# A change to a kernel

A Trainium2 kernel in raw Bass. Each change is traced through the code before it is run; then its result is given, and at the end why.

## The inputs

From the reference program:

~~~python
kernel_name = 'mk_gnn_preln_d1_gnn_r8_4cb004'
~~~

The reference program's inputs, by name, type and shape:

~~~text
x: float32 [6250, 96]
src: int32 [100000]
dst: int32 [100000]
edge_attr_4: float32 [100000, 4]
L0_gnn_W_node: float32 [96, 96]
L0_gnn_b_node: float32 [96]
L0_gnn_g_node: float32 [96]
L0_gnn_beta_node: float32 [96]
L0_gnn_W_edge: float32 [4, 96]
L0_gnn_b_edge: float32 [96]
L0_gnn_g_edge: float32 [96]
L0_gnn_beta_edge: float32 [96]
L0_gnn_W_msg: float32 [288, 96]
L0_gnn_b_msg: float32 [96]
L0_gnn_g_msg: float32 [96]
L0_gnn_beta_msg: float32 [96]
~~~

## The kernel

This version passes the check below. Parts that the changes do not touch are left out, as marked.

~~~python
import concourse.bass as bass
from concourse import mybir
from contextlib import ExitStack
N, E, C, EF = 6250, 100000, 96, 4
P = 128
TILE = P
TPG = 4
GROUP = TPG * TILE
NG = -(-E // GROUP)
NTILES = NG * TPG
LAST_EDGES = E - (NG - 1) * GROUP
LAST_TILES = -(-LAST_EDGES // TILE)
LAST_ROWS = LAST_EDGES - (LAST_TILES - 1) * TILE
EP = NG * GROUP
WIN = 96
NB = -(-(N + WIN) // P)
NP = NB * P
NQ = -(-NB // 4)
EPS = 1e-5
# ... lines 20 to 25 stand in the diff
RAW = 12
# ... lines 27 to 32 left out
GEN_WINS = -(-N // WIN)
M1 = C + 1
RAMP_AT = P
# ... lines 36 to 56 stand in the diff
        def sem(name):
            return ctx.enter_context(nc.semaphore(name))
        ring = sb("ring", [P, RING * TPG * C])
# ... lines 60 to 66 left out
        h_t, agg = big_a[:, :], big_a[0:M1, :]
        big_b = sb("big_b", [P, N])
        node_t, edge_f = big_b[0:C, :], big_b[:, 0:SPLIT_F]
# ... lines 70 to 115 stand in the diff
        consts_in = sem("consts_in")
        we_in = sem("we_in")
        dst_in = sem("dst_in")
        src_first = sem("src_first")
# ... lines 120 to 126 stand in the diff
        z_ready = sem("z_ready")
# ... lines 128 to 142 left out
        agg_zeroed = sem("agg_zeroed")
# ... lines 144 to 146 left out
        bad_ready = sem("bad_ready")
        bad_counted = sem("bad_counted")
        flag_ready = sem("flag_ready")
# ... lines 150 to 154 left out
        p1_x = [sem(f"p1_x{k}") for k in range(4)]
# ... lines 156 to 158 left out
        main_ready = sem("main_ready")
        gather_done = [sem(f"gather_done{k}") for k in range(4)]
        gathered = sem("gathered")
        x_main = [sem(f"x_main{k}") for k in range(2)]
# ... lines 163 to 179 stand in the diff
        gen_rows = sem("gen_rows")
# ... lines 181 to 183 left out
        gen_sum = sem("gen_sum")
# ... lines 185 to 196 stand in the diff
        out_made = sem("out_made")
# ... lines 198 to 202 left out
        def at(i, j):
            return i + j // BODY, j % BODY
        def num(i, j):
            return i * BODY + j
        def exists(i, j):
            return not isinstance(i, int) or 0 <= num(i, j) < NG
        def wait(eng, s, value):
            if not isinstance(value, int) or value > 0:
                eng.wait_ge(s, value)
        def tiles(i, j):
            return LAST_TILES if isinstance(i, int) and num(i, j) == NG - 1 else TPG
# ... lines 214 to 264 left out
        def _(sp):
# ... lines 266 to 268 left out
            sp.dma_start(src_idx[:, 0:RAW * TPG], src_cols[:, 0:RAW * TPG]).then_inc(src_first, 16)
            for c in range(NB // LN_CHUNK):
                b0 = c * LN_CHUNK
# ... lines 272 to 279 stand in the diff
                sp.dma_start(p_table[512 * q:512 * q + 128 * quad(q), :].rearrange("(b p) c -> p b c", p=P),
                             zn[:, 4 * q:4 * q + quad(q), :]).then_inc(p_stored, 16)
            for s, name in enumerate(("hi", "mid", "lo")):
                sp.wait_ge(split_step, 2 * s + 1)
                for k, (part, _) in enumerate(STACK):
# ... lines 285 to 296 stand in the diff
                        sp.dma_start(q_table[512 * q:512 * q + 128 * quad(q), :].rearrange("(b p) c -> p b c", p=P),
# ... lines 298 to 302 left out
            load_p1(P1_LOOPS, P1_TAIL)
# ... lines 304 to 320 stand in the diff
                def fast(i):
                    for j in range(BODY):
# ... lines 323 to 340 stand in the diff
                sp.wait_ge(out_ready, q + 1)
                sp.dma_start(out_t[:, 512 * q:512 * q + nodes(q)], node_t[:, 512 * q:512 * q + nodes(q)]).then_inc(
# ... lines 343 to 345 left out
        def _(pool):
# ... lines 347 to 350 left out
            def row_gather(tile, table, idx, done):
                nc.gpsimd.indirect_dma_start(
                    out=ring[:, tile * C:(tile + 1) * C], out_offset=None, in_=table,
                    in_offset=bass.IndirectOffsetOnAxis(ap=idx, axis=0)).then_inc(done, 16)
# ... lines 355 to 362 left out
            with pool.If(outside < 1):
                for g in range(RAW, NG + AHEAD):
# ... lines 365 to 372 left out
                    if h >= RAW:
                        pool.wait_ge(gather_done[h % 4], 64 * ((h - RAW) // 4) + 16 * tiles(0, h))
                        pool.sem_inc(gathered, 1)
            with pool.Else():
                pool.wait_ge(q_stored, 16 * NQ)
                pool.wait_ge(p_kept, NQ + RAW)
                with pool.Fori(0, NG) as g:
                    pool.wait_ge(gen_turn, g + 1)
                    pool.wait_ge(gen_dst, g * 32 + 32)
# ... lines 382 to 395 stand in the diff
            def keep_p(q):
                act.wait_ge(p_made, q + 1)
                nc.scalar.copy(rows_of(q).rearrange("p b c -> p (b c)"), pc[:, q % 2, 0:C * quad(q)]).then_inc(p_kept, 1)
            def split(s):
                act.wait_ge(split_step, 2 * s) if s else act.wait_ge(edge_in, 16)
                nc.scalar.copy(splits[:, s, :], edge_f).then_inc(split_step, 1)
# ... lines 402 to 408 left out
            def ln_root(c):
                _, b0, n = ln_blocks(c)
# ... lines 411 to 413 left out
            for c in range(N_LN):
                rows, b0, n = ln_blocks(c)
                act.wait_ge(z_scales, c + 1)
                for b in range(ln_by_act(c)):
                    last = nc.scalar.activation(rows[:, b, :], rows[:, b, :], ACT.Identity,
                                                bias=ln_shift[:, b0 + b:b0 + b + 1],
                                                scale=ln_rstd[:, b0 + b:b0 + b + 1])
                last.then_inc(z_by_act, 1)
# ... lines 422 to 429 left out
            split(1)
# ... lines 431 to 440 stand in the diff
            def p1_unit(i, k):
                u = i * 4 + k
                act.wait_ge(p1_lin, u + 1)
                wait(act, p1_stat, u - 1)
                nc.scalar.activation(r_sb[0:C, k % 2, :], (pa, pb)[k % 2][0:C, :, :].rearrange("c a b -> c (a b)"),
                                     ACT.Relu).then_inc(p1_relu, 1)
# ... lines 447 to 465 left out
            nc.scalar.sqrt(sc[:, 4:6], sc[:, 2:4]).then_inc(sqrt_done, 1)
            act.wait_ge(flag_ready, 1)
            outside = act.value_load(flag[0:1, 0:1], min_val=0, max_val=2 * P)
            act.wait_ge(main_ready, 1)
            with act.If(outside < 1):
                def keep_edges(i, j):
                    i, j = at(i, j)
                    if not exists(i, j):
                        return
# ... lines 475 to 496 stand in the diff
                def fast(i):
                    for j in range(BODY):
# ... lines 499 to 501 left out
            with act.Else():
                with act.Fori(0, NG) as g:
# ... lines 504 to 513 stand in the diff
        def _(pe):
            pe.wait_ge(consts_in, 16)
            def turn(q):
# ... lines 517 to 520 left out
                wait(pe, h_kept, q - 1 if q < NQ else q)
                for b in range(quad(q)):
                    last = nc.tensor.transpose(turned(q)[:, 128 * b:128 * b + 128], rows_of(q)[:, b, :], ident[:, :])
                last.then_inc(z_turned, 1)
            def table(q, w, made):
                for b in range(quad(q)):
                    last = nc.tensor.matmul(pc[:, q % 2, C * b:C * b + C], h_of(q)[:, 128 * b:128 * b + 128], w[:, :],
                                            start=True, stop=True)
                last.then_inc(made, 1)
            turn(0)
            pe.wait_ge(h_zeroed, 16)
            for q in range(NQ):
# ... lines 533 to 535 left out
                wait(pe, p_kept, q - 1)
# ... lines 537 to 543 stand in the diff
            def p1_unit(i, k):
                u = i * 4 + k
# ... lines 546 to 552 stand in the diff
                    turn(q)
# ... lines 554 to 558 left out
                for q in p1_quads(i, k):
                    wait(pe, q_kept, q - 1)
# ... lines 561 to 570 left out
            def keep_clock(n):
                for _ in range(n):
                    nc.tensor.matmul(pa[:, 1, :], ident_b[:, :], xs[:, 1, 0:GROUP], start=True, stop=True)
            pe.wait_ge(flag_ready, 1)
            outside = pe.value_load(flag[0:1, 0:1], min_val=0, max_val=2 * P)
            pe.wait_ge(main_ready, 1)
            with pe.If(outside < 1):
                def edges(i, j):
# ... lines 579 to 581 left out
                    g, n = num(i, j), tiles(i, j)
# ... lines 583 to 612 stand in the diff
                    pe.wait_ge(msg_relu, g + 1)
# ... lines 614 to 620 stand in the diff
                edges(0, 1)
                products(0, 0)
                def fast(i):
                    for j in range(BODY):
                        edges(i, j + 2)
                        products(i, j + 1)
                        if isinstance(i, int) and num(i, j) >= NG - 2:
# ... lines 628 to 663 stand in the diff
                                 start=True, stop=True).then_inc(out_made, 1)
        @block.vector
        def _(dve):
            steps = [0]
            def link(ins):
                steps[0] += 1
# ... lines 670 to 682 stand in the diff
                if c < N_LN:
# ... lines 684 to 686 left out
                for b in range(n):
                    last = V.bn_stats(ln_st[:, b0 + b, :], rows[:, b, :])
# ... lines 689 to 697 left out
            def ln_apply(c):
# ... lines 699 to 705 left out
                for b in range(ln_by_act(c), n):
                    last = V.tensor_scalar(rows[:, b, :], rows[:, b, :], ln_mean[:, b0 + b:b0 + b + 1],
# ... lines 708 to 720 left out
            V.tensor_copy(ident_b[:, :], ident[:, :])
            link(V.tensor_copy(we_split[:, 0, :], we5[:, :]))
            link(V.tensor_tensor(we5[:, :], we5[:, :], we_split[:, 0, :], ALU.subtract))
# ... lines 724 to 746 stand in the diff
                if c + 1 < N_LN + N_RAW_EARLY:
                    ln_stats(c + 1)
                ln_apply(c)
            def p1_body(i, units=4):
                for k in range(units):
                    u = i * 4 + k
                    dve.wait_ge(p1_relu, u + 1)
                    for half in range(2):
                        n = LAST_EDGES if isinstance(i, int) and 2 * u + half == NG - 1 else GROUP
                        last = V.bn_stats(edge_st[:, bass.ds(u * 2 + half, 1), :].rearrange("c a s -> c (a s)"),
# ... lines 757 to 764 left out
                V.bn_stats(node_st[:, bass.ds(i, 1), :].rearrange("c a s -> c (a s)"),
                           node_t[:, bass.ds(i * MLP_CHUNK, MLP_CHUNK)]).then_inc(node_stat, 1)
# ... lines 767 to 769 left out
            dve.wait_ge(p1_stat, NG // 2)
            link(V.bn_aggr(sc[:, 0:2], edge_st[:, :, :].rearrange("c g s -> c (g s)")))
            V.tensor_scalar(sc[:, 2:3], sc[:, 1:2], EPS, None, ALU.add)
            V.tensor_scalar(sc[:, 3:4], sc[:, 7:8], EPS, None, ALU.add).then_inc(sqrt_asked, 1)
            dve.wait_ge(sqrt_done, 1)
# ... lines 775 to 781 stand in the diff
                            ALU.subtract).then_inc(shift_ready, 1)
# ... lines 783 to 791 stand in the diff
                dve.wait_ge(res_in, i * 16 + 16)
                V.scalar_tensor_tensor(part, part, sc[:, 10:11], res[:, 0:n], ALU.mult,
                                       ALU.add).then_inc(node_added, 1)
            outside = dve.value_load(flag[0:1, 0:1], min_val=0, max_val=2 * P)
            with dve.If(outside < 1):
                def build_hot(i, j):
                    i, j = at(i, j)
# ... lines 799 to 812 stand in the diff
                        return
                    g, n = num(i, j), tiles(i, j) * C
                    dve.wait_ge(pre_summed, g + 1)
                    dve.wait_ge(gathered, g + 1)
                    V.tensor_tensor(pc[:, j % 2, 0:n], pc[:, j % 2, 0:n],
# ... lines 818 to 854 stand in the diff
                    V.tensor_tensor(pc[:, 0, 0:TPG * C], pc[:, 0, 0:TPG * C], ring[:, 0:TPG * C],
                                    ALU.add).then_inc(gen_step, 1)
# ... lines 857 to 870 stand in the diff
                    V.memset(flag[0:1, 0:1], 0).then_inc(gen_turn, 1)
# ... lines 872 to 879 stand in the diff
            dve.wait_ge(sqrt_done, 2)
            link(V.reciprocal(sc[:, 12:13], sc[:, 12:13]))
            link(V.tensor_tensor(sc[:, 8:9], sc[:, 12:13], vec[:, G_MSG:G_MSG + 1], ALU.mult))
            V.tensor_scalar(fold[:, 0:C], ident[0:C, 0:C], sc[:, 8:9], None, ALU.mult)
            link(V.tensor_tensor(sc[:, 9:10], sc[:, 0:1], sc[:, 8:9], ALU.mult))
            V.tensor_tensor(fold[:, C:M1], vec[:, BT_MSG:BT_MSG + 1], sc[:, 9:10],
                            ALU.subtract).then_inc(fold_ready, 1)
            dve.wait_ge(fold_turned, 1)
            V.tensor_copy(s_diag[:, :], pa[0:M1, 0, 0:C]).then_inc(diag_kept, 1)
            dve.wait_ge(node_added, LOOPS)
            for q in range(NQ):
                dve.wait_ge(out_made, q + 1)
                part = node_t[:, 512 * q:512 * q + nodes(q)]
                V.scalar_tensor_tensor(part, out_bank(q), sc[:, 14:15], part, ALU.add,
                                       ALU.add).then_inc(out_ready, 1)
def kernel(**inputs):
# ... lines 896 to 899 left out
    x, src, dst, ea = (_np.asarray(inputs[k]) for k in ("x", "src", "dst", "edge_attr_4"))
    w = {k[7:]: _np.asarray(v) for k, v in inputs.items() if k.startswith("L0_gnn_")}
    x_pad = _np.zeros((NP, C), x.dtype)
    x_pad[:N] = x
    src_pad = _np.full(IDX_W * TILE, N, src.dtype)
# ... lines 905 to 910 stand in the diff
    packed = _np.zeros((P, PACKED), _np.float32)
    packed[:, 0:P] = _np.eye(P)
    packed[:, RAMP_AT:RAMP_AT + WIN] = _np.arange(WIN)
    for k, part in enumerate((w["W_node"], w["W_msg"][:C], w["W_msg"][C:2 * C], w["W_msg"][2 * C:])):
        packed[:C, WN_AT + k * C:WN_AT + (k + 1) * C] = part
# ... lines 916 to 921 stand in the diff
    w_edge[1:, :C] = w["W_edge"]
    arrays = {
        "x_rows": x,
        "x_nodes": x_pad.reshape(NB, P, C).transpose(1, 0, 2),
# ... lines 926 to 932 stand in the diff
# ... lines 933 to 938 left out
    args.append(nc.dram_tensor("out_t", (C, N), _mybir.dt.float32, kind="ExternalOutput").ap())
# ... lines 940 to 942 left out
~~~

## The check

Each version is built for the chip and then run in the instruction-level simulator with its race detector on. The run must end, and the outputs must be finite and agree with the reference within bounds. A version can fail by a data race, a semaphore race, a deadlock, NaN or inf, wrong values, a read of memory that it has not written, or a refusal by the build. The simulator fills memory that was never written with NaN and refuses most reads of bytes that still belong to an earlier tile. The race detector takes semaphore waits and drains, with what follows from them, as order. Queue order serves between TensorE's matmuls and transposes, except in the row-tile case below; on another engine it does not order a compute instruction's write after an earlier compute instruction's read, whatever the distance. It also counts as data races, when nothing orders them, two engines on one PSUM bank and 32-partition quadrant, reads included; two matmuls from different row tiles of one tiling mode into one bank and quadrant; and two Pool instructions in which different Q7 cores both read or both write the same 16 partitions, the cores being counted from each operand's start partition. A wait on an engine's compute instruction covers its earlier compute instructions. Most reads of SBUF or PSUM bytes last written under another tensor's name are refused, padding included.

## Change 1, to the kernel above

~~~diff
--- before.py
+++ after.py
@@ -20,6 +20,11 @@
 STACK = (("hi", "hi"), ("hi", "mid"), ("hi", "lo"), ("mid", "hi"), ("mid", "mid"), ("lo", "hi"))
 EROWS = EF + 1
 KROWS = len(STACK) * EROWS
+TWIN = 30
+REL_T, REL_G = KROWS, KROWS + 3
+KX = KROWS + 6
+ROWS, ROW_F = EP // 1024, 1024
+ROW_LAST = E - (ROWS - 1) * ROW_F
 SPLIT_F = EROWS * EP // P
 BODY = 4
 LOOPS = NG // BODY
@@ -36,21 +41,23 @@
 WN_AT = RAMP_AT + WIN
 BM_AT = WN_AT + 4 * C
 VEC_AT = BM_AT + C
-PACKED = VEC_AT + 7
+HOT_AT = VEC_AT + 7
+PACKED = HOT_AT + TWIN + WIN
 P1_LOOPS = NG // 8
 P1_TAIL = NG % 8 // 2
 Q_LOOPS = 3
 RAW_LOOPS = 3
 P1_PEELED = Q_LOOPS + RAW_LOOPS
 MLP_CHUNK = N // (P1_LOOPS + 1)
-MW = C + 1 + C
-W_GATHER, W_SUMS, W_SCALES, W_DIAG = (8, 4), 5, 9, 2
-def graph_layer(nc, x_rows, x_nodes, x_t, src_cols, dst_cols, group_base, edge_rows, packed, w_edge, out_t):
+HW = WIN + C + 1
+W_GATHER, W_SCALES, W_DIAG = (8, 4), 9, 2
+def graph_layer(nc, x_rows, x_nodes, x_t, src_cols, dst_cols, dst_rows, row_bases, tile_bases, edge_rows, packed, w_edge,
+                out_t):
     fp32, bf16, i32 = mybir.dt.float32, mybir.dt.bfloat16, mybir.dt.int32
     ALU, ACT, AX = mybir.AluOpType, mybir.ActivationFunctionType, mybir.AxisListType.X
     p_table = nc.dram_tensor("p_table", (NP, C), fp32, kind="Internal").ap()
     q_table = nc.dram_tensor("q_table", (NP, C), fp32, kind="Internal").ap()
-    x_stack = nc.dram_tensor("x_stack", (KROWS, EP), bf16, kind="Internal").ap()
+    x_stack = nc.dram_tensor("x_stack", (KX, EP), bf16, kind="Internal").ap()
     with ExitStack() as ctx:
         def sb(name, shape, dt=fp32):
             return ctx.enter_context(nc.sbuf_tensor(name, shape, dt))
@@ -70,46 +77,48 @@
         res = sb("res", [C, NODE_CHUNK])
         xs = sb("xs", [P, 4, 2 * GROUP], bf16)
         src_idx = sb("src_idx", [P, NTILES], i32)
-        dst_rel = sb("dst_rel", [P, NG, TPG])
-        base_b = sb("base_b", [P, NG], i32)
-        hot = sb("hot", [P, 4, TPG, WIN])
-        dst_i = hot[:, :, :, :].bitcast(i32).rearrange("p a t w -> p (a t w)")
-        dst_i2 = hot[:, 2:4, :, :].bitcast(i32).rearrange("p a t w -> p (a t w)")
+        bases = sb("bases", [1, NG + NTILES], i32)
+        row_base = sb("row_base", [ROWS, 10], i32)
         r_sb = sb("r_sb", [P, 2, 2 * GROUP])
+        rel, rel_sq = r_sb[0:ROWS, 0, :], r_sb[0:ROWS, 1, :]
+        hm = sb("hm", [P, BODY, TPG, HW])
+        rel_out = hm[:, :, :, :].rearrange("p j t w -> p (j t w)").bitcast(bf16)[0:ROWS, 0:6 * ROW_F].rearrange(
+            "p (k f) -> p k f", k=6)
+        w3q = sb("w3q", [P, BODY, TPG, C])
+        dst_i = w3q[:, :, :, :].rearrange("p j t c -> p (j t c)").bitcast(i32)[0:ROWS, 0:ROW_F]
         hot_n = sb("hot_n", [P, 2, GROUP])
-        msg = sb("msg", [P, 2, TPG, MW])
-        acc = sb("acc", [P, TPG, MW])
+        zeros = sb("zeros", [P, NP // 10])
+        gram = sb("gram", [M1, M1])
+        gen_i = sb("gen_i", [P, TPG], i32)
+        far4 = sb("far4", [P, TPG])
         edge_st = sb("edge_st", [C, NG, 6])
         node_st = sb("node_st", [C, P1_LOOPS + 1, 6])
         ln_buf = sb("ln_buf", [P, 2, 6 * (NB + RAW * TPG)])
         ln_st = ln_buf[:, 0, :].rearrange("p (b s) -> p b s", s=6)
         ln_w = ln_buf[:, 1, :].rearrange("p (s b) -> p s b", s=6)
-        hot_b = ln_buf[:, :, :].rearrange("p a f -> p (a f)")[:, 0:2 * TPG * WIN].bitcast(bf16).rearrange(
-            "p (a t w) -> p a t w", a=4, w=WIN)
         ident_b = sb("ident_b", [P, P], bf16)
-        q_win = sb("q_win", [P, 4, C])
         ones = sb("ones", [P, 1])
         pk = sb("pk", [P, PACKED])
         ident, ramp = pk[:, 0:P], pk[:, RAMP_AT:RAMP_AT + WIN]
         wn, w1, w2 = (pk[:, WN_AT + k * C:WN_AT + (k + 1) * C] for k in range(3))
         w3 = pk[0:C, WN_AT + 3 * C:WN_AT + 4 * C]
         bm_row, vec = pk[0:M1, BM_AT:BM_AT + C], pk[0:C, VEC_AT:VEC_AT + 7]
-        w3c = sb("w3c", [P, C])
         we5 = sb("we5", [EROWS, M1])
         we_split = sb("we_split", [EROWS, 3, M1], bf16)
-        we_stack = sb("we_stack", [P, M1], bf16)
+        we_stack = sb("we_stack", [P, P], bf16)
+        hot_coef = sb("hot_coef", [P, WIN], bf16)
         sc = sb("sc", [C, 16])
         t_col = sb("t_col", [C, M1])
         fold = sb("fold", [C, M1])
+        diag = sb("diag", [C, C])
         s_diag = sb("s_diag", [M1, C])
-        bad = sb("bad", [P, 4])
+        bad = sb("bad", [P, 8])
         flag = sb("flag", [1, 1], i32)
         ln_rstd, ln_mean, ln_shift = ln_w[:, 3, :], ln_w[:, 4, :], ln_w[:, 5, :]
         pa = ctx.enter_context(nc.psum_tensor("pa", [P, 2, 512], fp32))
         pb = ctx.enter_context(nc.psum_tensor("pb", [P, 2, 512], fp32))
         pc = ctx.enter_context(nc.psum_tensor("pc", [P, 2, 512], fp32))
         pd = ctx.enter_context(nc.psum_tensor("pd", [P, 2, 512], fp32))
-        pb_b = pb[:, :, :].bitcast(bf16)
         B_NODE, G_NODE, BT_NODE, G_EDGE, BT_EDGE, G_MSG, BT_MSG = range(7)
         x_in = [sem(f"x_in{c}") for c in range(NB // LN_CHUNK)]
         edge_in = sem("edge_in")
@@ -120,7 +129,8 @@
         src_in = sem("src_in")
         zeroed = sem("zeroed")
         h_zeroed = sem("h_zeroed")
-        rows_cleared = sem("rows_cleared")
+        rel_ready = sem("rel_ready")
+        rel_stored = sem("rel_stored")
         dve_step = sem("dve_step")
         ln_var = sem("ln_var")
         ln_sqrt = sem("ln_sqrt")
@@ -163,17 +173,14 @@
         q_in = [sem(f"q_in{k}") for k in range(4)]
         edge_lin = sem("edge_lin")
         edge_relu = sem("edge_relu")
-        turn_built = sem("turn_built")
+        hot_lin = sem("hot_lin")
         hot_built = sem("hot_built")
-        hot_turned = sem("hot_turned")
-        hot_kept = sem("hot_kept")
         pre_summed = sem("pre_summed")
         pre_added = sem("pre_added")
         msg_relu = sem("msg_relu")
-        msg_square = sem("msg_square")
         win_summed = sem("win_summed")
         win_added = sem("win_added")
-        acc_added = sem("acc_added")
+        gram_added = sem("gram_added")
         node_added = sem("node_added")
         gen_turn = sem("gen_turn")
         gen_x = sem("gen_x")
@@ -185,12 +192,11 @@
         gen_dst = sem("gen_dst")
         gen_pre = sem("gen_pre")
         gen_msg = sem("gen_msg")
-        gen_square = sem("gen_square")
+        gen_gram = sem("gen_gram")
         gen_hot = sem("gen_hot")
         gen_win = sem("gen_win")
         gen_step = sem("gen_step")
         messages_done = sem("messages_done")
-        sums_made = sem("sums_made")
         fold_ready = sem("fold_ready")
         fold_turned = sem("fold_turned")
         diag_kept = sem("diag_kept")
@@ -272,8 +278,7 @@
                 sp.dma_start(zn[:, b0:b0 + LN_CHUNK, :], x_nodes[:, b0:b0 + LN_CHUNK, :]).then_inc(x_in[c], 16)
             sp.wait_ge(zeroed, 1)
             sp.dma_start(big_a[C:P, :].rearrange("c (a b) -> c a b", b=NP // 10),
-                         acc[0:P - C, :, :].rearrange("c t m -> c (t m)")[:, 0:NP // 10].unsqueeze(1).to_broadcast(
-                             [P - C, 10, NP // 10])).then_inc(h_zeroed, 16)
+                         zeros[0:P - C, :].unsqueeze(1).to_broadcast([P - C, 10, NP // 10])).then_inc(h_zeroed, 16)
             sp.dma_start(edge_f, edge_rows).then_inc(edge_in, 16)
             for q in range(NQ):
                 sp.wait_ge(p_kept, q + 1)
@@ -285,12 +290,15 @@
                     if part == name:
                         sp.dma_start(stack_rows(k), splits[:, s, :]).then_inc(stack_stored, 16)
             sp.wait_ge(stack_stored, 16 * len(STACK))
-            sp.wait_ge(rows_cleared, 1)
+            sp.wait_ge(rel_ready, 1)
+            for k in range(6):
+                sp.dma_start(x_stack[KROWS + k:KROWS + k + 1, :].rearrange("r (p f) -> p (r f)", p=ROWS),
+                             rel_out[:, k, :]).then_inc(rel_stored, 16)
             def load_p1(i, units=4):
                 for k in range(units):
                     u = i * 4 + k
                     wait(sp, p1_lin, u - 3)
-                    sp.dma_start(xs[0:KROWS, k, :], x_stack[:, bass.ts(u, 2 * GROUP)]).then_inc(p1_x[k], 16)
+                    sp.dma_start(xs[0:KROWS, k, :], x_stack[0:KROWS, bass.ts(u, 2 * GROUP)]).then_inc(p1_x[k], 16)
                 if isinstance(i, int) and 0 < i <= Q_LOOPS:
                     for q in [q for j in range(4) for q in p1_quads(i - 1, j)]:
                         sp.wait_ge(q_kept, q + 1)
@@ -304,17 +312,17 @@
             sp.wait_ge(node_made, P1_LOOPS + 1)
             sp.wait_ge(zeroed, 1)
             sp.dma_start(agg[0:C, :].rearrange("c (a b) -> c a b", b=NP // 10),
-                         acc[0:C, :, :].rearrange("c t m -> c (t m)")[:, 0:NP // 10].unsqueeze(1).to_broadcast(
-                             [C, 10, NP // 10])).then_inc(agg_zeroed, 16)
+                         zeros[0:C, :].unsqueeze(1).to_broadcast([C, 10, NP // 10])).then_inc(agg_zeroed, 16)
             sp.dma_start(agg[C:M1, :].rearrange("c (a b) -> c a b", b=NP // 16),
-                         acc[C:M1, :, :].rearrange("c t m -> c (t m)")[:, 0:NP // 16].unsqueeze(1).to_broadcast(
-                             [1, 16, NP // 16])).then_inc(agg_zeroed, 16)
+                         zeros[C:M1, 0:NP // 16].unsqueeze(1).to_broadcast([1, 16, NP // 16])).then_inc(agg_zeroed, 16)
             def load_res(i):
                 wait(sp, node_added, i)
                 n = node_cols(i)
                 sp.dma_start(res[:, 0:n], x_t[:, bass.ds(i * NODE_CHUNK, n)]).then_inc(res_in, 16)
             sp.wait_ge(p1_lin, NG // 2)
             sp.wait_ge(q_stored, 16 * NQ)
+            sp.wait_ge(rel_stored, 16 * 6)
+            sp.wait_ge(main_ready, 1)
             sp.wait_ge(flag_ready, 1)
             outside = sp.value_load(flag[0:1, 0:1], min_val=0, max_val=2 * P)
             with sp.If(outside < 1):
@@ -323,18 +331,21 @@
                         g = num(i, j)
                         if j % 2 == 0:
                             wait(sp, edge_lin, g - 2)
-                            sp.dma_start(xs[0:KROWS, j // 2, :], x_stack[:, bass.ds(g * GROUP, 2 * GROUP)]).then_inc(
+                            sp.dma_start(xs[0:KX, j // 2, :], x_stack[:, bass.ds(g * GROUP, 2 * GROUP)]).then_inc(
                                 x_main[j // 2], 16)
                         wait(sp, pre_summed, g - 3)
-                        base = sp.value_load(base_b[0:1, bass.ds(g, 1)], min_val=0, max_val=N - 1)
-                        sp.dma_start(q_win[0:WIN, j, :], q_table[bass.ds(base, WIN), :]).then_inc(q_in[j], 16)
+                        _, at_node = nc.values_load_multi_w_load_instructions(
+                            bases[0:1, bass.ds(g * TPG + NG, TPG)], [mybir.EngineType.SP], min_val=0, max_val=N - 1)
+                        for t in range(tiles(i, j)):
+                            sp.dma_start(w3q[M1:M1 + TWIN, j, t, :], q_table[bass.ds(at_node[t], TWIN), :]).then_inc(
+                                q_in[j], 16)
                     load_res(i)
                 passes(sp, fast)
             with sp.Else():
                 with sp.Fori(0, NG) as g:
                     sp.wait_ge(gen_turn, g + 1)
-                    sp.dma_start(xs[0:KROWS, 0, 0:GROUP], x_stack[:, bass.ds(g * GROUP, GROUP)]).then_inc(gen_x, 16)
-                    sp.dma_start(dst_i2[:, 0:TPG], dst_cols[:, bass.ds(g * TPG, TPG)]).then_inc(gen_dst, 16)
+                    sp.dma_start(xs[0:KX, 0, 0:GROUP], x_stack[:, bass.ds(g * GROUP, GROUP)]).then_inc(gen_x, 16)
+                    sp.dma_start(gen_i[:, :], dst_cols[:, bass.ds(g * TPG, TPG)]).then_inc(gen_dst, 16)
                     sp.dma_start(src_idx[:, 0:TPG], src_cols[:, bass.ds(g * TPG, TPG)]).then_inc(gen_dst, 16)
                 passes(sp, load_res)
             for q in range(NQ):
@@ -382,14 +393,15 @@
                     pool.sem_inc(gen_claimed, 1)
                     for t in range(TPG):
                         row_gather(t, p_table, src_idx[:, t:t + 1], gen_rows)
-                        row_gather(TPG + t, q_table, dst_i2[:, t:t + 1], gen_rows)
+                        row_gather(TPG + t, q_table, gen_i[:, t:t + 1], gen_rows)
         @block.scalar
         def _(act):
             act.dma_start(src_idx[:, RAW * TPG:NTILES], src_cols[:, RAW * TPG:NTILES]).then_inc(src_in, 16)
             act.dma_start(pk[:, :], packed).then_inc(consts_in, 16)
             act.dma_start(we5[:, :], w_edge).then_inc(we_in, 16)
-            act.dma_start(dst_i[:, 0:NTILES], dst_cols).then_inc(dst_in, 16)
-            act.dma_start(base_b[:, :], group_base.partition_broadcast(P)).then_inc(dst_in, 16)
+            act.dma_start(dst_i, dst_rows).then_inc(dst_in, 16)
+            act.dma_start(row_base[:, :], row_bases).then_inc(dst_in, 16)
+            act.dma_start(bases[:, :], tile_bases).then_inc(dst_in, 16)
             def keep_h(q):
                 act.wait_ge(z_turned, q + 1)
                 nc.scalar.activation(h_of(q)[0:C, :], turned(q), ACT.Relu).then_inc(h_kept, 1)
@@ -431,10 +443,9 @@
             split(2)
             for c in range(N_LN, N_LN + N_RAW_EARLY):
                 ln_root(c)
-            act.wait_ge(rows_cleared, 1)
             act.wait_ge(we_ready, 1)
             for k, (_, part) in enumerate(STACK):
-                act.dma_start(we_stack[k * EROWS:(k + 1) * EROWS, :],
+                act.dma_start(we_stack[k * EROWS:(k + 1) * EROWS, 0:M1],
                               we_split[:, ("hi", "mid", "lo").index(part), :]).then_inc(we_placed, 16)
             act.wait_ge(p_stored, 16 * NQ)
             act.wait_ge(split_step, 5)
@@ -475,22 +486,17 @@
                     g, n = num(i, j), tiles(i, j) * TILE
                     act.wait_ge(edge_lin, g + 1)
                     wait(act, pre_summed, g - 1)
-                    nc.scalar.activation(r_sb[0:M1, j % 2, 0:n], pa[0:M1, j % 2, 0:n], ACT.Relu).then_inc(edge_relu, 1)
-                    act.wait_ge(hot_turned, g + 1)
-                    nc.scalar.copy(hot_n[0:WIN, j % 2, 0:n], pb_b[0:WIN, j % 2, 0:n]).then_inc(hot_kept, 1)
+                    nc.scalar.activation(r_sb[:, j % 2, 0:n], pa[:, j % 2, 0:n], ACT.Relu).then_inc(edge_relu, 1)
                 def keep_messages(i, j):
                     i, j = at(i, j)
                     if not exists(i, j):
                         return
                     g, n = num(i, j), tiles(i, j)
-                    wait(act, win_summed, g - 1)
-                    wait(act, acc_added, g - 1)
+                    wait(act, win_summed, g - 3)
                     act.wait_ge(pre_added, g + 1)
-                    nc.scalar.activation(msg[:, j % 2, 0:n, 0:C],
+                    nc.scalar.activation(hm[:, j, 0:n, WIN:WIN + C],
                                          pc[:, j % 2, 0:n * C].rearrange("p (t c) -> p t c", c=C),
                                          ACT.Relu).then_inc(msg_relu, 1)
-                    act.wait_ge(msg_relu, g + 1)
-                    nc.scalar.square(msg[:, j % 2, 0:n, M1:MW], msg[:, j % 2, 0:n, 0:C]).then_inc(msg_square, 1)
                 keep_edges(0, 0)
                 keep_edges(0, 1)
                 keep_messages(0, 0)
@@ -504,10 +510,9 @@
                     act.wait_ge(gen_lin, g + 1)
                     nc.scalar.activation(r_sb[0:M1, 0, 0:GROUP], pa[0:M1, 0, :], ACT.Relu).then_inc(gen_relu, 1)
                     act.wait_ge(gen_pre, g + 1)
-                    nc.scalar.activation(msg[:, 0, :, 0:C], pc[:, 0, 0:TPG * C].rearrange("p (t c) -> p t c", c=C),
+                    nc.scalar.activation(hm[:, 0, :, WIN:WIN + C],
+                                         pc[:, 0, 0:TPG * C].rearrange("p (t c) -> p t c", c=C),
                                          ACT.Relu).then_inc(gen_msg, 1)
-                    act.wait_ge(gen_msg, g + 1)
-                    nc.scalar.square(msg[:, 0, :, M1:MW], msg[:, 0, :, 0:C]).then_inc(gen_square, 1)
             act.wait_ge(sqrt_asked, 2)
             nc.scalar.sqrt(sc[:, 12:13], sc[:, 11:12]).then_inc(sqrt_done, 1)
         @block.tensor
@@ -537,7 +542,7 @@
                 table(q, w1, p_made)
                 if q == NQ - 1:
                     pe.wait_ge(bad_ready, 1)
-                    nc.tensor.matmul(pd[0:1, 0, 0:2], ones[:, :], bad[:, 2:4], start=True,
+                    nc.tensor.matmul(pd[0:1, 0, 0:4], ones[:, :], bad[:, 4:8], start=True,
                                      stop=True).then_inc(bad_counted, 1)
             pe.wait_ge(p_kept, NQ)
             pe.wait_ge(we_placed, 16 * len(STACK))
@@ -546,7 +551,7 @@
                 pe.wait_ge(p1_x[k], i * 16 + 16)
                 wait(pe, p1_relu, u - 1)
                 for half in range(2):
-                    last = nc.tensor.matmul((pa, pb)[k % 2][0:M1, half, :], we_stack[:, :],
+                    last = nc.tensor.matmul((pa, pb)[k % 2][0:M1, half, :], we_stack[:, 0:M1],
                                             xs[:, k, half * GROUP:(half + 1) * GROUP], start=True, stop=True)
                 last.then_inc(p1_lin, 1)
                 for q in p1_raw_turn(i, k):
@@ -583,30 +588,27 @@
                     if j % 2 == 0:
                         pe.wait_ge(x_main[j // 2], i * 16 + 16)
                     wait(pe, edge_relu, g - 1)
-                    nc.tensor.matmul(pa[0:M1, j % 2, 0:n * TILE], we_stack[:, :],
+                    nc.tensor.matmul(pa[:, j % 2, 0:n * TILE], we_stack[:, :],
                                      xs[:, j // 2, j % 2 * GROUP:j % 2 * GROUP + n * TILE],
                                      start=True, stop=True).then_inc(edge_lin, 1)
-                    pe.wait_ge(turn_built, g + 1)
-                    wait(pe, hot_kept, g - 1)
+                    wait(pe, hot_built, g - 1)
                     for t in range(n):
-                        last = nc.tensor.transpose(pb_b[0:WIN, j % 2, t * TILE:(t + 1) * TILE], hot_b[:, j, t, :],
-                                                   ident_b[:, :])
-                    last.then_inc(hot_turned, 1)
+                        at_edge = j % 2 * GROUP + t * TILE
+                        last = nc.tensor.matmul(pb[:, j % 2, t * WIN:(t + 1) * WIN],
+                                                xs[:, j // 2, at_edge:at_edge + TILE], hot_coef[:, :],
+                                                start=True, stop=True)
+                    last.then_inc(hot_lin, 1)
                 def products(i, j):
                     i, j = at(i, j)
                     if not exists(i, j):
                         return
                     g, n = num(i, j), tiles(i, j)
                     pe.wait_ge(edge_relu, g + 1)
-                    pe.wait_ge(hot_kept, g + 1)
-                    pe.wait_ge(q_in[j], i * 16 + 16)
+                    pe.wait_ge(q_in[j], i * (16 * TPG) + 16 * n)
                     wait(pe, msg_relu, g - 1)
                     for t in range(n):
-                        out = pc[:, j % 2, t * C:(t + 1) * C]
-                        nc.tensor.matmul(out, r_sb[:, j % 2, t * TILE:(t + 1) * TILE], w3c[:, :],
-                                         start=True, stop=False)
-                        last = nc.tensor.matmul(out, hot_n[:, j % 2, t * TILE:(t + 1) * TILE], q_win[:, j, :],
-                                                start=False, stop=True)
+                        last = nc.tensor.matmul(pc[:, j % 2, t * C:(t + 1) * C], r_sb[:, j % 2, t * TILE:(t + 1) * TILE],
+                                                w3q[:, j, t, :], start=True, stop=True)
                     last.then_inc(pre_summed, 1)
                 def window_sum(i, j):
                     g, n = num(i, j), tiles(i, j)
@@ -614,7 +616,7 @@
                     wait(pe, win_added, g - 1)
                     pe.wait_ge(hot_built, g + 1)
                     for t in range(n):
-                        last = nc.tensor.matmul(pd[0:M1, j % 2, 0:WIN], msg[:, j % 2, t, 0:M1], hot[:, j, t, :],
+                        last = nc.tensor.matmul(pd[0:M1, j % 2, 0:HW], hm[:, j, t, WIN:HW], hm[:, j, t, :],
                                                 start=(t == 0), stop=(t == n - 1))
                     last.then_inc(win_summed, 1)
                 edges(0, 0)
@@ -628,36 +630,34 @@
                             keep_clock(W_GATHER[num(i, j) - (NG - 2)])
                         window_sum(i, j)
                 passes(pe, fast)
-                keep_clock(W_SUMS)
             with pe.Else():
                 with pe.Fori(0, NG) as g:
                     pe.wait_ge(gen_turn, g + 1)
                     pe.wait_ge(gen_x, g * 16 + 16)
-                    nc.tensor.matmul(pa[0:M1, 0, :], we_stack[:, :], xs[:, 0, 0:GROUP],
+                    nc.tensor.matmul(pa[0:M1, 0, :], we_stack[:, 0:M1], xs[:, 0, 0:GROUP],
                                      start=True, stop=True).then_inc(gen_lin, 1)
                     pe.wait_ge(gen_relu, g + 1)
                     for t in range(TPG):
-                        last = nc.tensor.matmul(pc[:, 0, t * C:(t + 1) * C], r_sb[:, 0, t * TILE:(t + 1) * TILE],
-                                                w3c[:, :], start=True, stop=True)
+                        last = nc.tensor.matmul(pc[:, 0, t * C:(t + 1) * C], r_sb[0:M1, 0, t * TILE:(t + 1) * TILE],
+                                                w3q[0:M1, 0, 0, :], start=True, stop=True)
                     last.then_inc(gen_sum, 1)
+                    pe.wait_ge(gen_msg, g + 1)
+                    for t in range(TPG):
+                        last = nc.tensor.matmul(pd[0:M1, 1, 0:M1], hm[:, 0, t, WIN:HW], hm[:, 0, t, WIN:HW],
+                                                start=(t == 0), stop=(t == TPG - 1))
+                    last.then_inc(gen_gram, 1)
                     with pe.Fori(0, GEN_WINS) as w:
-                        pe.wait_ge(gen_msg, g + 1)
                         pe.wait_ge(gen_hot, g * GEN_WINS + w + 1)
                         for t in range(TPG):
-                            last = nc.tensor.matmul(pd[0:M1, 0, 0:WIN], msg[:, 0, t, 0:M1], hot[:, 0, t, :],
+                            last = nc.tensor.matmul(pd[0:M1, 0, 0:WIN], hm[:, 0, t, WIN:HW], hm[:, 0, t, 0:WIN],
                                                     start=(t == 0), stop=(t == TPG - 1))
                         last.then_inc(gen_win, 1)
-            pe.wait_ge(messages_done, 1)
-            for k, lo in ((0, 0), (1, M1)):
-                for t in range(TPG):
-                    last = nc.tensor.matmul(pd[0:C, 0, k:k + 1], acc[:, t, lo:lo + C], ones[:, :],
-                                            start=(t == 0), stop=(t == TPG - 1))
-            last.then_inc(sums_made, 1)
             keep_clock(W_SCALES)
             pe.wait_ge(fold_ready, 1)
             nc.tensor.transpose(pa[0:M1, 0, 0:C], fold[:, :], ident[0:C, 0:C]).then_inc(fold_turned, 1)
             keep_clock(W_DIAG)
             pe.wait_ge(diag_kept, 1)
+            pe.wait_ge(messages_done, 1)
             for q in range(NQ):
                 wait(pe, out_ready, q - 3)
                 nc.tensor.matmul(out_bank(q), s_diag[:, :], agg[:, 512 * q:512 * q + nodes(q)],
@@ -670,13 +670,14 @@
                 ins.then_inc(dve_step, 1)
                 dve.wait_ge(dve_step, steps[0])
             V = nc.vector
-            V.memset(acc[:, :, :], 0.0).then_inc(zeroed, 1)
+            V.memset(zeros[:, :], 0.0).then_inc(zeroed, 1)
             V.memset(ones[:, :], 1.0)
             V.memset(t_col[:, :], 0.0)
             V.memset(we_stack[:, :], 0.0)
             V.memset(xs[:, :, :], 0.0)
-            V.memset(w3c[:, :], 0.0)
-            V.memset(q_win[:, :, :], 0.0)
+            V.memset(hot_coef[:, :], 0.0)
+            V.memset(gram[:, :], 0.0)
+            V.memset(hot_n[:, :, :], 0.0)
             V.memset(bad[:, :], 0.0)
             def ln_stats(c):
                 rows, b0, n = ln_blocks(c)
@@ -724,23 +725,30 @@
             link(V.tensor_copy(we_split[:, 1, :], we5[:, :]))
             link(V.tensor_tensor(we5[:, :], we5[:, :], we_split[:, 1, :], ALU.subtract))
             V.tensor_copy(we_split[:, 2, :], we5[:, :]).then_inc(we_ready, 1)
-            dve.wait_ge(dst_in, 32)
-            rel = dst_rel[:, :, :].rearrange("p g t -> p (g t)")
-            far = msg[:, :, :, :].rearrange("p a t w -> p (a t w)")[:, 0:NTILES]
-            link(V.tensor_tensor(dst_rel[:, :, :], dst_i[:, 0:NTILES].rearrange("p (g t) -> p g t", t=TPG),
-                                 base_b[:, :].unsqueeze(2).to_broadcast([P, NG, TPG]), ALU.subtract))
-            full = (NG - 1) * TPG + LAST_TILES - 1
-            link(V.tensor_scalar(far, rel, -(WIN - 1) / 2.0, None, ALU.add))
-            link(V.tensor_tensor(far, far, far, ALU.mult))
-            V.tensor_reduce(bad[:, 0:1], far[:, 0:full], AX, ALU.max)
-            link(V.tensor_copy(bad[0:LAST_ROWS, 1:2], far[0:LAST_ROWS, full:full + 1]))
-            V.tensor_scalar(bad[:, 2:4], bad[:, 0:2], (WIN / 2.0) ** 2, None, ALU.is_gt).then_inc(bad_ready, 1)
-            for k in range(2):
-                V.memset(msg[:, k, :, C:M1], 1.0)
-            V.memset(r_sb[:, :, :], 0.0)
-            V.memset(hot_n[:, :, :], 0.0).then_inc(rows_cleared, 1)
+            V.tensor_copy(we_stack[0:KX, M1:M1 + TWIN], pk[0:KX, HOT_AT:HOT_AT + TWIN])
+            V.tensor_copy(hot_coef[0:KX, :], pk[0:KX, HOT_AT + TWIN:HOT_AT + TWIN + WIN])
+            dve.wait_ge(dst_in, 48)
+            for k, (at_base, n_base, window) in enumerate(((0, 8, TWIN), (8, 2, WIN))):
+                steps_f = ROW_F // n_base
+                link(V.tensor_tensor(rel.rearrange("p (b f) -> p b f", b=n_base),
+                                     dst_i.rearrange("p (b f) -> p b f", b=n_base),
+                                     row_base[:, at_base:at_base + n_base].unsqueeze(2).to_broadcast(
+                                         [ROWS, n_base, steps_f]), ALU.subtract))
+                V.tensor_copy(rel_out[:, 3 * k, :], rel)
+                link(V.tensor_tensor(rel_sq, rel, rel, ALU.mult))
+                link(V.tensor_copy(rel_out[:, 3 * k + 1, :], rel_sq))
+                link(V.tensor_tensor(rel_out[:, 3 * k + 2, :], rel_sq, rel_out[:, 3 * k + 1, :], ALU.subtract))
+                link(V.tensor_scalar(rel, rel, -(window - 1) / 2.0, None, ALU.add))
+                link(V.tensor_tensor(rel, rel, rel, ALU.mult))
+                V.tensor_reduce(bad[0:ROWS, 2 * k:2 * k + 1], rel[:, 0:ROW_LAST], AX, ALU.max)
+                link(V.tensor_reduce(bad[0:ROWS - 1, 2 * k + 1:2 * k + 2], rel[0:ROWS - 1, ROW_LAST:ROW_F], AX, ALU.max))
+                last = V.tensor_scalar(bad[:, 4 + 2 * k:6 + 2 * k], bad[:, 2 * k:2 * k + 2], (window / 2.0) ** 2, None,
+                                       ALU.is_gt)
+            last.then_inc(bad_ready, 1)
+            dve.sem_inc(rel_ready, 1)
+            V.memset(w3q[:, :, :, :], 0.0)
             dve.wait_ge(bad_counted, 1)
-            V.tensor_reduce(flag[0:1, 0:1], pd[0:1, 0, 0:2], AX, ALU.max).then_inc(flag_ready, 1)
+            V.tensor_reduce(flag[0:1, 0:1], pd[0:1, 0, 0:4], AX, ALU.max).then_inc(flag_ready, 1)
             take_off(1)
             ln_stats(N_LN)
             for c in range(N_LN, N_LN + N_RAW_EARLY):
@@ -775,7 +783,8 @@
             link(V.reciprocal(sc[:, 4:6], sc[:, 4:6]))
             V.tensor_tensor(sc[:, 8:9], sc[:, 4:5], vec[:, G_EDGE:G_EDGE + 1], ALU.mult)
             link(V.tensor_tensor(sc[:, 10:11], sc[:, 5:6], vec[:, G_NODE:G_NODE + 1], ALU.mult))
-            V.tensor_scalar(w3c[0:C, :], w3[:, :], sc[:, 8:9], None, ALU.mult)
+            V.tensor_scalar(w3q[0:C, :, :, :].rearrange("p j t c -> p (j t) c"),
+                            w3.unsqueeze(1).to_broadcast([C, BODY * TPG, C]), sc[:, 8:9], None, ALU.mult)
             V.tensor_tensor(sc[:, 9:10], sc[:, 0:1], sc[:, 8:9], ALU.mult)
             link(V.tensor_tensor(sc[:, 13:14], sc[:, 6:7], sc[:, 10:11], ALU.mult))
             V.tensor_tensor(t_col[:, C:M1], vec[:, BT_EDGE:BT_EDGE + 1], sc[:, 9:10],
@@ -783,9 +792,14 @@
             link(V.tensor_tensor(sc[:, 14:15], vec[:, BT_NODE:BT_NODE + 1], sc[:, 13:14], ALU.subtract))
             V.memset(fold[:, :], 0.0)
             dve.wait_ge(agg_zeroed, 32)
+            dve.wait_ge(rel_stored, 16 * 6)
+            V.memset(hm[:, :, :, HW - 1:HW], 1.0)
             dve.wait_ge(p_kept, NQ + RAW)
             dve.wait_ge(shift_made, 1)
-            V.tensor_tensor(w3c[C:M1, :], pd[C:M1, 0, 0:C], bm_row[C:M1, :], ALU.add).then_inc(main_ready, 1)
+            V.tensor_tensor(w3q[C:M1, :, :, :].rearrange("p j t c -> p (j t) c"),
+                            pd[C:M1, 0, 0:C].unsqueeze(1).to_broadcast([1, BODY * TPG, C]),
+                            bm_row[C:M1, :].unsqueeze(1).to_broadcast([1, BODY * TPG, C]),
+                            ALU.add).then_inc(main_ready, 1)
             def add_node(i):
                 n = node_cols(i)
                 part = node_t[:, bass.ds(i * NODE_CHUNK, n)]
@@ -799,14 +813,10 @@
                     if not exists(i, j):
                         return
                     g, n = num(i, j), tiles(i, j)
-                    wait(dve, hot_turned, g - 3)
-                    rel = dst_rel[:, bass.ds(g, 1), 0:n].rearrange("p a t -> p (a t)").unsqueeze(2).to_broadcast(
-                        [P, n, WIN])
-                    V.tensor_tensor(hot_b[:, j, 0:n, :], rel, ramp[:, :].unsqueeze(1).to_broadcast([P, n, WIN]),
-                                    ALU.is_equal).then_inc(turn_built, 1)
+                    dve.wait_ge(hot_lin, g + 1)
                     wait(dve, win_summed, g - 3)
-                    V.tensor_tensor(hot[:, j, 0:n, :], rel, ramp[:, :].unsqueeze(1).to_broadcast([P, n, WIN]),
-                                    ALU.is_equal).then_inc(hot_built, 1)
+                    V.tensor_scalar(hm[:, j, 0:n, 0:WIN], pb[:, j % 2, 0:n * WIN].rearrange("p (t w) -> p t w", w=WIN),
+                                    0.0, None, ALU.max).then_inc(hot_built, 1)
                 def add_gathered(i, j):
                     i, j = at(i, j)
                     if not exists(i, j):
@@ -818,37 +828,33 @@
                                     ring[:, bass.ds((g % RING) * (TPG * C), n)], ALU.add).then_inc(pre_added, 1)
                 def add_sums(i, j, base):
                     g, n = num(i, j), tiles(i, j)
-                    dve.wait_ge(msg_square, g + 1)
-                    wait(dve, acc_added, g)
-                    V.tensor_tensor(acc[:, 0:n, :], acc[:, 0:n, :], msg[:, j % 2, 0:n, :],
-                                    ALU.add).then_inc(acc_added, 1)
-                    if isinstance(g, int) and g == NG - 1:
-                        dve.wait_ge(acc_added, NG)
-                        dve.wait_ge(win_added, NG - 1)
-                        dve.sem_inc(messages_done, 1)
                     dve.wait_ge(win_summed, g + 1)
+                    wait(dve, gram_added, g)
+                    V.tensor_tensor(gram[:, :], gram[:, :], pd[0:M1, j % 2, WIN:HW], ALU.add).then_inc(gram_added, 1)
                     wait(dve, win_added, g)
                     V.tensor_tensor(agg[:, bass.ds(base, WIN)], agg[:, bass.ds(base, WIN)], pd[0:M1, j % 2, 0:WIN],
                                     ALU.add).then_inc(win_added, 1)
-                for j in range(3):
+                for j in range(2):
                     build_hot(0, j)
                 add_gathered(0, 0)
                 def fast(i):
                     for j in range(BODY):
-                        base = dve.value_load(base_b[0:1, bass.ds(num(i, j), 1)], min_val=0, max_val=N - 1)
-                        build_hot(i, j + 3)
+                        base = dve.value_load(bases[0:1, bass.ds(num(i, j), 1)], min_val=0, max_val=N - 1)
+                        build_hot(i, j + 2)
                         add_gathered(i, j + 1)
                         add_sums(i, j, base)
                         if j == 1:
                             add_node(i)
                 passes(dve, fast)
+                dve.wait_ge(gram_added, NG)
+                dve.wait_ge(win_added, NG)
+                dve.sem_inc(messages_done, 1)
             with dve.Else():
                 dve.wait_ge(src_in, 16)
                 dve.sem_inc(gen_turn, 1)
-                far4 = bad[:, 0:TPG]
                 with dve.Fori(0, NG) as g:
                     dve.wait_ge(gen_dst, g * 32 + 32)
-                    V.tensor_copy(far4, dst_i2[:, 0:TPG]).then_inc(gen_step, 1)
+                    V.tensor_copy(far4[:, :], gen_i[:, :]).then_inc(gen_step, 1)
                     dve.wait_ge(gen_sum, g + 1)
                     dve.wait_ge(gen_rows, g * (32 * TPG) + 32 * TPG)
                     per = GEN_WINS * 2 + 3
@@ -857,14 +863,14 @@
                     dve.wait_ge(gen_step, g * per + 2)
                     V.tensor_tensor(pc[:, 0, 0:TPG * C], pc[:, 0, 0:TPG * C], ring[:, TPG * C:2 * TPG * C],
                                     ALU.add).then_inc(gen_pre, 1)
-                    dve.wait_ge(gen_square, g + 1)
-                    V.tensor_tensor(acc[:, :, :], acc[:, :, :], msg[:, 0, :, :], ALU.add).then_inc(gen_step, 1)
+                    dve.wait_ge(gen_gram, g + 1)
+                    V.tensor_tensor(gram[:, :], gram[:, :], pd[0:M1, 1, 0:M1], ALU.add).then_inc(gen_step, 1)
                     with dve.Fori(0, GEN_WINS) as w:
-                        V.tensor_tensor(hot[:, 0, :, :], far4.unsqueeze(2).to_broadcast([P, TPG, WIN]),
+                        V.tensor_tensor(hm[:, 0, :, 0:WIN], far4[:, :].unsqueeze(2).to_broadcast([P, TPG, WIN]),
                                         ramp[:, :].unsqueeze(1).to_broadcast([P, TPG, WIN]),
                                         ALU.is_equal).then_inc(gen_hot, 1)
                         dve.wait_ge(gen_win, g * GEN_WINS + w + 1)
-                        V.tensor_scalar(far4, far4, -float(WIN), None, ALU.add).then_inc(gen_step, 1)
+                        V.tensor_scalar(far4[:, :], far4[:, :], -float(WIN), None, ALU.add).then_inc(gen_step, 1)
                         V.tensor_tensor(agg[:, bass.ds(w * WIN, WIN)], agg[:, bass.ds(w * WIN, WIN)],
                                         pd[0:M1, 0, 0:WIN], ALU.add).then_inc(gen_step, 1)
                         dve.wait_ge(gen_step, g * per + w * 2 + 5)
@@ -872,8 +878,10 @@
                 dve.wait_ge(gen_turn, NG + 1)
                 passes(dve, add_node)
                 dve.sem_inc(messages_done, 1)
-            dve.wait_ge(sums_made, 1)
-            link(V.tensor_scalar(sc[:, 0:2], pd[0:C, 0, 0:2], 1.0 / E, None, ALU.mult))
+            link(V.tensor_tensor(diag[:, :], gram[0:C, 0:C], ident[0:C, 0:C], ALU.mult))
+            link(V.tensor_reduce(sc[:, 1:2], diag[:, :], AX, ALU.add))
+            V.tensor_scalar(sc[:, 0:1], gram[0:C, C:M1], 1.0 / E, None, ALU.mult)
+            link(V.tensor_scalar(sc[:, 1:2], sc[:, 1:2], 1.0 / E, None, ALU.mult))
             link(V.tensor_tensor(sc[:, 2:3], sc[:, 0:1], sc[:, 0:1], ALU.mult))
             link(V.tensor_tensor(sc[:, 3:4], sc[:, 1:2], sc[:, 2:3], ALU.subtract))
             V.tensor_scalar(sc[:, 11:12], sc[:, 3:4], 0.0, EPS, ALU.max, ALU.add).then_inc(sqrt_asked, 1)
@@ -905,6 +913,12 @@
     src_pad[:E] = src
     dst_pad = _np.full(EP, N, dst.dtype)
     dst_pad[:E] = dst
+    dst_far = _np.full(EP, 4 * N, dst.dtype)
+    dst_far[:E] = dst
+    row_bases = _np.concatenate([dst_far[::TILE].reshape(ROWS, 8), dst_far[::GROUP].reshape(ROWS, 2)], axis=1)
+    dst_zero = _np.zeros(EP, dst.dtype)
+    dst_zero[:E] = dst
+    bases = _np.concatenate([dst_zero[::GROUP], dst_zero[::TILE]])[None, :]
     rows = _np.zeros((EROWS, EP), ea.dtype)
     rows[0, :E] = 1.0
     rows[1:, :E] = ea.T
@@ -916,6 +930,13 @@
     packed[C, BM_AT:BM_AT + C] = w["b_msg"]
     for k, name in enumerate(("b_node", "g_node", "beta_node", "g_edge", "beta_edge", "g_msg", "beta_msg")):
         packed[:C, VEC_AT + k] = w[name]
+    for at, rel, n in ((HOT_AT, REL_T, TWIN), (HOT_AT + TWIN, REL_G, WIN)):
+        w_at = _np.arange(n)
+        low = (1 - w_at * w_at) % 64
+        packed[0, at:at + n] = 1 - w_at * w_at - low
+        packed[EROWS, at:at + n] = low
+        packed[rel, at:at + n] = 2 * w_at
+        packed[rel + 1:rel + 3, at:at + n] = -1.0
     w_edge = _np.zeros((EROWS, M1), _np.float32)
     w_edge[0, :C] = w["b_edge"]
     w_edge[0, C] = 1.0
@@ -926,7 +947,9 @@
         "x_t": x.T,
         "src_cols": src_pad.reshape(IDX_W, TILE).T,
         "dst_cols": dst_pad.reshape(NTILES, TILE).T,
-        "group_base": dst_pad[::GROUP],
+        "dst_rows": dst_far.reshape(ROWS, ROW_F),
+        "row_bases": row_bases,
+        "tile_bases": bases,
         "edge_rows": rows.reshape(P, SPLIT_F),
         "packed": packed,
         "w_edge": w_edge,
~~~

### Trace

1. The diff, hunk by hunk:
   - Constants: TWIN=30, KROWS=30, KX=36, M1=97, HW=193. NG=196, EP=100352, ROWS=98, ROW_LAST=672, and `packed` is wider.
   - `x_stack` gains 6 rows of relative indices.
   - SBUF: `hm` replaces `hot`/`msg`, `w3q` replaces `w3c`/`q_win`. `zeros`, `gram`, `bases`, `row_base`, `gen_i`, `far4` and `diag` are new, and `we_stack` becomes [P,P].
   - Semaphores: `rel_ready`, `rel_stored`, `hot_lin`, `gram_added`, `gen_gram` in; `rows_cleared` and the turn, kept, square, acc and sums ones out.
   - SP: zero sources, six `rel_stored` DMAs, `main_ready` wait, xs rows 0:KX, four `q_in` DMAs per group.
   - ACT: `dst_in` becomes 48, `rows_cleared` is removed, relu over 128 partitions, square is removed.
   - PE: hot matmuls from `xs` into `pb`, one product matmul per tile, Gram columns in `pd`.
   - DVE: relative rows, flag of 4 counts, `w3q` fill, `build_hot` from `pb`, Gram sum.
   - Host: new arrays and coefficients.

2. Are the views in bounds? `hm` holds 4·4·193=3088 fp32 = 6176 bf16, and `rel_out` takes 6144. `w3q` holds 1536 words against 1024 for `dst_i`. `we_stack` columns 97:127 fit 128. Banks: hot output is 4·96=384 columns and `pd` takes 193, each within 512. The total SBUF sum cannot be formed from the printed lines; the listed tensors grow by about 5 KiB.

3. Does the one-hot come out right? The sum is 1-w²-low + low + 2w·rel - rel² = 1-(rel-w)², and relu gives 1 at w=rel and at most 0 elsewhere. The coefficient 1-w²-low is a multiple of 64, down to -141·64, which fits 8 bits; 2w≤190 fits too. rel² up to 9025 is split into a bf16 part and a small remainder. Rows 0 and 5 of the stack both carry the "hi" ones row. Padding in the tiles that are used has rel near 4N minus a base, so -rel² dominates and relu gives 0. Last group: LAST_EDGES=160, so 2 tiles; wholly padded tiles are skipped. The values hold.

4. Do the setup chains close? In the `rel` loop each overwrite of `rel` or `rel_sq` follows a `link`, and `dve.sem_inc(rel_ready, 1)` comes after the last `rel_out` write was linked. `V.memset(w3q...)` follows linked reads of `dst_i`. The hm ones column waits `rel_stored` 96. SP reads `bases` after `main_ready`, which DVE raises behind `dst_in` 48. `we_ready` comes after the `we_stack` memset on DVE, so ACT's DMAs into columns 0:97 are ordered after it; PE uses DVE's later copy into columns 97:127 only after `main_ready`. `main_ready` itself needs `agg_zeroed`, `rel_stored`, `p_kept` and `shift_made`. SP issues its own two before waiting, so no cycle shows.

5. Products: rows of `w3q` are 0:96 weights, 96 bias, 97:127 q window, 127 zero by the memset. `r_sb` row 127 is relu of a zero column. `q_in[j]` needs i·64+64; the last group (j=3, i=48) needs 48·64+32, and two DMAs were issued. SP reissues into slot j only after `pre_summed` g-3, so product g-4 is done and no increments of two rounds mix.

6. hm slots: for g=4, slot 0, both ACT and DVE wait `win_summed` ≥ 1, so window 0 has been read. `pb` bank j%2: PE for g waits `hot_built` ≥ g-1, which covers g-2's read. `pd`: PE waits `win_added` g-1, raised after both the Gram and window reads of g-2. These close.

7. `xs` now has a second reader. In `edges`, the first matmul ends in `.then_inc(edge_lin, 1)`, and only afterwards come the new ones:
   `last = nc.tensor.matmul(pb[:, j % 2, t * WIN:(t + 1) * WIN], xs[:, j // 2, at_edge:at_edge + TILE], hot_coef[:, :], ...)`, then `last.then_inc(hot_lin, 1)`.
   SP refills with `wait(sp, edge_lin, g - 2)` and then `sp.dma_start(xs[0:KX, j // 2, :], ...)`. Does that wait cover the hot matmuls? Run by hand: g=0 fills slot 0 for groups 0 and 1, g=2 fills slot 1. For g=4, j=0, i=1: SP waits `edge_lin` ≥ 2. The second increment is group 1's edge matmul. Group 1's four hot matmuls, reading `xs[:, 0, 512:1024]`, come after that increment, and a wait on an instruction covers only earlier ones. The DMA writes rows 0:36 of exactly these columns.

8. Does another SP wait order it? Before g=4, SP has waited `pre_summed` for g≤3, where g-3≤0, so nothing. Group 4's own `pre_summed` wait of 1 stands after the xs DMA. `load_res(0)` waits `node_added` 0, which is skipped. The `q_in` and `x_main` semaphores point from SP to PE. PE further waits `hot_built` only at g≥2, which says nothing to SP.

9. A middle trip, g=100: the last `pre_summed` wait was 96 (for g=99), so product 95 is done. PE order is edges(g'), products(g'-1), so this implies edges(96) at most. Group 97's hot matmuls, in the slot being refilled, are still uncovered. `load_res` of the preceding pass waits `node_added` 24, raised by `add_node` at j=1 of pass 23, around group 93, with hot groups built to 94 or 95. It does not cover 97 either. Last refill, g=194: `edge_lin` ≥ 192 leaves group 191's hot matmuls open in the same way.

10. In the old code the edge matmul was the only reader of `xs` in this loop, since the hot transpose read `hot_b`; its `edge_lin` wait was enough. The change moved the hot operand into `xs` without moving the wait. TensorE queue order does not help, as the other party is a DMA; the Trainium skill, "DMA: Bandwidth & Descriptors", gives the author only semaphores for such order.

11. The remaining tail: `keep_clock` writes `pa` bank 1 only once group 195's relu has been waited for; `messages_done` follows `gram_added` and `win_added` at 196. Neither fails.

12. Weighing: arithmetic, slots and banks hold. The one break is the refill of `xs` for group 4 against group 1's hot matmuls, unordered whatever the timing and recurring at every refill. The detector should report a data race there; wrong values would appear only if the DMA landed early.

Verdict before the run: it fails with a data race (chance of passing: 4 in 100).

### Result

The version failed with a data race.

~~~text
RaceCondition: Single-core race (core 0)
WRITE(xs) without proper synchronization with prior op READ(xs) which is PE instruction #476, but this WRITE is only synchronized with PE instructions through #475. The current op is SDMA packets on HWDGE queue of SP (qSPDynamicHW) engines 0,1,2,3,4,5,6,7,8,9,10,11 (#165 on engine 0).
Prior Instruction I-5022 :  PE Matmult out=[dt.float32@pb_set+512:[[1024, 128], [1, 96]]] in=[dt.bfloat16@hot_coef_set:[[96, 128], [1, 96]], dt.bfloat16@xs_set+512:[[4096, 128], [1, 128]]] start_tensor_calc=True stop_tensor_calc=True tile_size=(128, 128) tile_position=(0, 0) 
Current Instruction I-496 :  SP DMACopy out=[dt.bfloat16@xs_set:[[4096, 36], [1, 1024]], R64[SP_bcreg0_lo:SP_bcreg0_hi]] in=[dt.bfloat16@x_stack_set:R[SP_tmp_494][[100352, 36], [1, 1024]], R64[SP_bcreg0_lo:SP_bcreg0_hi]] queue=qSPDynamicHW mode=Copy oob_is_err=True cce_op=AluOpType.bypass single_packet=False ant_dge_precooked=True  update:S[x_main0]+=16
~~~

## Trying a fix

Step 7: PE #476 reads `hot_coef` and `xs_set+512`, group 1's first hot matmul; #475, its edge matmul, is all that `edge_lin` covers when the `x_main0` DMA refills 36 rows. The refill must wait for the last hot matmul: `hot_lin`, at the same count.

~~~diff
--- before.py
+++ after.py
@@ -331,5 +331,5 @@
                         g = num(i, j)
                         if j % 2 == 0:
-                            wait(sp, edge_lin, g - 2)
+                            wait(sp, hot_lin, g - 2)
                             sp.dma_start(xs[0:KX, j // 2, :], x_stack[:, bass.ds(g * GROUP, 2 * GROUP)]).then_inc(
                                 x_main[j // 2], 16)
~~~

For group 4, `hot_lin` at 2 follows group 1's last hot matmul and, through PE order, both earlier edge matmuls; later refills repeat this. The new wait adds a path through `hot_built`, but hot matmuls of group 97 need only builds through 95 and loads issued before the refill at 100, so no cycle shows. The other printed slot waits cover their last readers. What remains is a fault in left-out lines or in the numerics. Chance of passing: 87 in 100.

The patched version passed the check.

The run confirms the repair for the drawn inputs in the simulator; the patched version was not run on a chip. It cures the fault: the refill follows the edge and hot matmuls that read its slot. The forecast's "need only builds through 95 and loads" is too narrow: PE also waits `edge_relu` and `msg_relu` on that path. Still no cycle shows.

## Why change 1 failed

The rule comes from the check: a wait on an engine's compute instruction covers that instruction and the engine's earlier compute instructions, not those queued behind it. Before the change `edge_lin` sufficed, because the transposes read `hot_b`, not `xs`.

A chip is exposed too: by the Trainium skill, "DMA: Bandwidth & Descriptors", DMA engines do not wait on semaphores, so SP must wait before issuing the refill. Whether the overwrite would land early was not run.

The trace in hindsight. The verdict before the run was right, and by the reported cause. Step 7 decided it, though "exactly these columns" is too narrow: the DMA writes all 1024 columns of the slot, group 1's 512 among them. Step 9 holds on recount. In step 8, "PE further waits `hot_built` only at g≥2" is true of `edges` alone: `window_sum` waits `hot_built` at `g + 1` from group 0 on. That wait orders nothing for SP, so the step's finding stands.

Step 10 is false where it says "the edge matmul was the only reader of `xs` in this loop". `keep_clock` reads `xs[:, 1, 0:GROUP]` there too, at groups 194 and 195, but after the last refill (g=194), so the finding stands.

Step 2 left the SBUF total open; the build accepted it. The pass of the patched version shows no fault in the simulator in the values, chains and slots that steps 3 to 6 and 11 treat, on the drawn inputs and the branch that they take.

To carry over. When a change gives a buffer another reader, check that each later write of those bytes is ordered after that reader's last instruction, for instance by the semaphore that gates the write or by another chain of waits. A wait on an earlier instruction of the reader's engine does not give that order.
